# A change to a kernel

A Trainium2 kernel in Tile for eight cores. Each change is traced through the code before it is run; then its result is given, and at the end why.

## The inputs

From the reference program:

~~~python
kernel_name = 'mk_decoder_postln_d1_seqx_r8_08af9e'
~~~

The reference program's inputs, by name, type and shape, before any split over the cores:

~~~text
x: bfloat16 [2, 256, 512]
ctx_4096: bfloat16 [2, 512, 512]
L0_attn_A_log: bfloat16 [512, 16]
L0_attn_D: bfloat16 [512]
L0_attn_x_proj_w: bfloat16 [48, 512]
L0_attn_dt_proj_w: bfloat16 [512, 16]
L0_attn_dt_proj_b: bfloat16 [512]
L0_xattn_Wq: bfloat16 [512, 4096]
L0_xattn_Wk: bfloat16 [512, 1024]
L0_xattn_Wv: bfloat16 [512, 1024]
L0_xattn_Wo: bfloat16 [4096, 512]
L0_xattn_q_norm_w: bfloat16 [128]
L0_xattn_k_norm_w: bfloat16 [128]
L0_ffn_W_gate: bfloat16 [512, 8]
L0_ffn_b_gate: bfloat16 [8]
L0_ffn_W_e: bfloat16 [8, 512, 512]
L0_ffn_b_e: bfloat16 [8, 512]
~~~

## The kernel

This version passes the check below.

~~~python
from concourse import mybir
import concourse.bass as bass
BF = mybir.dt.bfloat16
FH = mybir.dt.float16
F32 = mybir.dt.float32
U32 = mybir.dt.uint32
I32 = mybir.dt.int32
ET = mybir.EngineType
ACT = mybir.ActivationFunctionType
ALU = mybir.AluOpType
RG = [list(range(8))]
def input_shard_spec():
    quad = ("core_b", "hbm")
    return {
        "x": ("core_a", None, None),
        "ctx_4096": ("core_a", None, None),
        "L0_attn_A_log": (quad, None),
        "L0_attn_D": (quad,),
        "L0_attn_dt_proj_w": (quad, None),
        "L0_attn_dt_proj_b": (quad,),
        "L0_xattn_Wq": (None, quad),
        "L0_xattn_Wk": (None, quad),
        "L0_xattn_Wv": (None, quad),
        "L0_xattn_Wo": (quad, None),
    }
BANK = 2048
LIMIT = 3600.0
class Pinned:
    def __init__(self, tc, engine):
        self.tc, self.engine, self.pinning, self.last = tc, engine, True, None
    def __getattr__(self, name):
        fn = getattr(self.engine, name)
        def call(*args, **kwargs):
            ins = fn(*args, **kwargs)
            if self.pinning:
                self.tc.keep_in_program_order(ins)
                if self.last is not None:
                    self.tc.add_manual_dep(
                        ins.ins, self.last.ins.name,
                        mybir.DependencyInfo(mybir.DependencyClass.NoSync, mybir.DependencyReason.DATA),
                        reason="program order")
                self.last = ins
            return ins
        return call
    def release(self):
        self.pinning, self.last = False, None
def kernel(tc, ins, outs):
    nc = tc.nc
    V, S, P, T, SY = (Pinned(tc, e) for e in (nc.vector, nc.scalar, nc.gpsimd, nc.tensor, nc.sync))
    with tc.sbuf_pool(name="cst", bufs=1) as cst, tc.sbuf_pool(name="wrk", bufs=2) as wrk, \
            tc.psum_pool(name="ps", bufs=1) as ps:
        def bank(name, first, n=1, shape=(128, 512), dt=F32):
            return ps.tile(list(shape), dt, name=name, tag="bank%d_%d" % (first, n), bufs=n, offset=first * BANK)
        def misc(name, shape=(128, 512), dt=F32):
            return bank(name, 6, 2, shape, dt)
        def sb(shape, dt, name, tag=None):
            return cst.tile(list(shape), dt, name=name, tag=tag or name, bufs=1)
        def flat(ap):
            return ap.rearrange("p a b -> p (a b)")
        def after(dma, ins_):
            tc.add_manual_dep(dma.ins, ins_.ins.name,
                              mybir.DependencyInfo(mybir.DependencyClass.Sync, mybir.DependencyReason.DATA),
                              reason="load order")
        nc.scalar.preload_act_table_set("natural_log_exp_and_others")
        x_sb = sb([128, 2, 512], BF, "x_sb")
        for t in range(2):
            SY.dma_start(out=x_sb[:, t], in_=ins["x"][0, t * 128:(t + 1) * 128, :])
        xpw = sb([48, 512], BF, "xpw")
        SY.dma_start(out=xpw[:], in_=ins["L0_attn_x_proj_w"][:, :])
        dtw = sb([128, 16], BF, "dtw")
        S.dma_start(out=dtw[:], in_=ins["L0_attn_dt_proj_w"][:, :])
        alog = sb([128, 16], BF, "alog")
        S.dma_start(out=alog[:], in_=ins["L0_attn_A_log"][:, :])
        dtb = sb([1, 128], BF, "dtb")
        S.dma_start(out=dtb[:], in_=ins["L0_attn_dt_proj_b"][:].unsqueeze(0))
        dvec = sb([128, 1], BF, "dvec")
        SY.dma_start(out=dvec[:], in_=ins["L0_attn_D"][:].unsqueeze(1))
        qnw = sb([128, 1], BF, "qnw")
        SY.dma_start(out=qnw[:], in_=ins["L0_xattn_q_norm_w"][:].unsqueeze(1))
        knw = sb([128, 1], BF, "knw")
        SY.dma_start(out=knw[:], in_=ins["L0_xattn_k_norm_w"][:].unsqueeze(1))
        ctx = sb([128, 4, 512], BF, "ctx")
        SY.dma_start(out=ctx[:], in_=ins["ctx_4096"][0].rearrange("(t p) d -> p t d", p=128))
        wk = sb([128, 4, 256], BF, "wk")
        SY.dma_start(out=wk[:], in_=ins["L0_xattn_Wk"].rearrange("(k p) c -> p k c", p=128))
        wv = sb([128, 4, 256], BF, "wv")
        SY.dma_start(out=wv[:], in_=ins["L0_xattn_Wv"].rearrange("(k p) c -> p k c", p=128))
        wq = sb([128, 4, 1024], BF, "wq")
        SY.dma_start(out=wq[:], in_=ins["L0_xattn_Wq"].rearrange("(k p) c -> p k c", p=128))
        wo = sb([128, 8, 512], BF, "wo")
        wg = sb([128, 4, 8], BF, "wg")
        bg = sb([1, 8], BF, "bg")
        be = sb([8, 512], BF, "be")
        we = sb([128, 8, 4, 512], BF, "we")
        def load_expert(e, dep=None):
            d = SY.dma_start(out=we[:, e], in_=ins["L0_ffn_W_e"][e].rearrange("(k p) h -> p k h", p=128))
            if dep is not None:
                after(d, dep)
        load_expert(0)
        load_expert(1)
        onesb = sb([128, 256], BF, "onesb")
        V.memset(onesb[:], 1.0)
        eps5 = sb([128, 1], F32, "eps5")
        V.memset(eps5[:], 1e-5)
        kep = sb([128, 1], F32, "kep")
        V.memset(kep[:], 128e-6)
        kel = sb([128, 1], F32, "kel")
        V.memset(kel[:], 128e-11)
        quart = sb([1, 128], BF, "quart")
        V.memset(quart[:], 0.25)
        qep = sb([4, 1], F32, "qep")
        V.memset(qep[:], 1e-11)
        ident = sb([128, 128], BF, "ident")
        P.memset(ident[:], 1.0)
        P.affine_select(out=ident[:], in_=ident[:], pattern=[[-1, 128]], compare_op=ALU.is_equal,
                        fill=0.0, base=0, channel_multiplier=1)
        e1 = sb([128, 128, 16], FH, "e1")
        for c in range(4):
            P.tensor_copy(e1[:, c * 32:(c + 1) * 32, :],
                          ident[:, c * 32:(c + 1) * 32].unsqueeze(2).to_broadcast([128, 32, 16]))
        da = [sb([128, 8, 130], F32, "da%d" % c) for c in range(2)]
        ub = [[sb([128, 8, 130], FH, "ub%d%d" % (hf, c)) for c in range(2)] for hf in range(2)]
        for c in range(2):
            P.memset(da[c][:, :, 0:2], 0.0)
            P.memset(ub[0][c][:, :, 0:2], 0.0)
            P.memset(ub[1][c][:, :, 0:1], 0.0)
        fold = sb([128, 256], FH, "fold")
        P.memset(fold[:], 1.0)
        P.affine_select(out=fold[:], in_=fold[:], pattern=[[-16, 256]], compare_op=ALU.is_ge,
                        fill=0.0, base=2048, channel_multiplier=1)
        P.affine_select(out=fold[:], in_=fold[:], pattern=[[16, 256]], compare_op=ALU.is_ge,
                        fill=0.0, base=15 - 2048, channel_multiplier=-1)
        def warm(n, first, cols=256):
            w_ps = bank("warm", first, 1, (128, cols))
            for _ in range(n):
                T.matmul(w_ps[:], lhsT=onesb[:, 0:128], rhs=onesb[:, 0:cols], start=True, stop=True)
        warm(8, 5)
        pid = nc.vector.partition_id()
        identh = sb([128, 128], FH, "identh")
        V.tensor_copy(identh[:], ident[:])
        amat = sb([128, 16], F32, "amat")
        S.activation(amat[:], alog[:], ACT.Exp)
        amh = sb([128, 16], FH, "amh")
        S.mul(amh[:], amat[:], -1.0)
        ea = sb([128, 128, 16], FH, "ea")
        def build_ea(eng, c):
            eng.tensor_tensor(ea[:, c * 32:(c + 1) * 32, :],
                              identh[:, c * 32:(c + 1) * 32].unsqueeze(2).to_broadcast([128, 32, 16]),
                              amh[:].unsqueeze(1).to_broadcast([128, 32, 16]), ALU.mult)
        xT_ps = bank("xT_ps", 0, 1, (128, 4, 256), BF)
        xT = sb([128, 4, 256], BF, "xT")
        def turn_x(t):
            for k in range(4):
                T.transpose(xT_ps[:, k, t * 128:(t + 1) * 128], x_sb[:, t, k * 128:(k + 1) * 128], ident[:])
        def take_x(t):
            V.tensor_copy(xT[:, :, t * 128:(t + 1) * 128], xT_ps[:, :, t * 128:(t + 1) * 128])
        dtwT_ps = bank("dtwT_ps", 2, 1, (16, 128), BF)
        dtwT = sb([16, 128], BF, "dtwT")
        w2_ps = bank("w2_ps", 3, 1, (128, 4, 128))
        w2 = sb([128, 4, 128], FH, "w2")
        wp_ps = misc("wp_ps", (128, 4, 48), BF)
        turn_x(0)
        T.transpose(dtwT_ps[:], dtw[:], ident[:])
        S.copy(dtwT[:], dtwT_ps[:])
        turn_x(1)
        take_x(0)
        for k in range(4):
            T.matmul(w2_ps[:, k, :], lhsT=xpw[0:16, k * 128:(k + 1) * 128], rhs=dtwT[:], start=True, stop=True)
        S.copy(w2[:], w2_ps[:])
        take_x(1)
        for k in range(4):
            T.transpose(wp_ps[:, k, :], xpw[:, k * 128:(k + 1) * 128], ident[0:48, 0:48])
        wB = sb([128, 4, 8, 16], BF, "wB")
        wC = sb([128, 4, 8, 16], BF, "wC")
        V.tensor_copy(wB[:], wp_ps[:, :, 16:32].unsqueeze(2).to_broadcast([128, 4, 8, 16]))
        z_ps = bank("z_ps", 5, 1, (128, 256))
        for k in range(4):
            T.matmul(z_ps[:], lhsT=w2[:, k, :], rhs=xT[:, k, :], start=k == 0, stop=False)
        T.matmul(z_ps[:], lhsT=dtb[:], rhs=onesb[0:1, :], start=False, stop=True)
        xo = sb([128, 256], BF, "xo")
        V.tensor_copy(xo[:], xT[:, bass.ds(pid % 4, 1), :].rearrange("p a f -> p (a f)"))
        build_ea(V, 0)
        build_ea(V, 1)
        V.tensor_copy(wC[:], wp_ps[:, :, 32:48].unsqueeze(2).to_broadcast([128, 4, 8, 16]))
        za = sb([128, 256], F32, "za")
        dt = sb([128, 256], FH, "dt")
        u = sb([128, 256], FH, "u")
        def steps(hf):
            r = slice(hf * 128, hf * 128 + 128)
            S.activation(za[:, r], z_ps[:, r], ACT.Abs)
            S.activation(za[:, r], za[:, r], ACT.Exp, scale=-1.0)
            S.activation(za[:, r], za[:, r], ACT.Ln, bias=1.0)
        def steps_v(hf):
            r = slice(hf * 128, hf * 128 + 128)
            V.scalar_tensor_tensor(dt[:, r], z_ps[:, r], 0.0, za[:, r], ALU.max, ALU.add)
            V.tensor_tensor(u[:, r], dt[:, r], xo[:, r], ALU.mult)
        bc_ps = bank("bc_ps", 4, 1, (128, 2, 256))
        def project_bc(i, w):
            for k in range(4):
                T.matmul(bc_ps[:, i, :], lhsT=w[:, k].rearrange("p a b -> p (a b)"), rhs=xT[:, k, :],
                         start=k == 0, stop=k == 3)
        bcs = sb([128, 2, 256], FH, "bcs")
        steps(0)
        project_bc(0, wB)
        project_bc(1, wC)
        steps_v(0)
        S.copy(bcs[:, 0], bc_ps[:, 0])
        steps(1)
        tsl = [slice(hf * 128, hf * 128 + 128) for hf in range(2)]
        da_ps, ub_ps, us, h, hc, y_ps = {}, {}, {}, {}, {}, {}
        def mm_da(hf, c):
            da_ps[hf, c] = ps.tile([128, 1024], F32, name="da_ps", tag="da", bufs=1, offset=0)
            for q in range(8):
                g = c * 8 + q
                T.matmul(da_ps[hf, c][:, q * 128:(q + 1) * 128], lhsT=flat(ea[:, g * 8:(g + 1) * 8, :]),
                         rhs=dt[:, tsl[hf]], start=True, stop=True)
        def mm_ub(hf, c):
            ub_ps[hf, c] = ps.tile([128, 1024], F32, name="ub_ps", tag="ub", bufs=1, offset=2 * BANK)
            for q in range(8):
                g = c * 8 + q
                T.matmul(ub_ps[hf, c][:, q * 128:(q + 1) * 128], lhsT=flat(e1[:, g * 8:(g + 1) * 8, :]),
                         rhs=u[:, tsl[hf]], start=True, stop=True)
        def decay(hf, c):
            S.activation(da[c][:, :, 2:130], da_ps[hf, c][:].rearrange("p (a b) -> p a b", a=8), ACT.Exp)
        def us_copy(hf, c):
            us[hf, c] = wrk.tile([128, 8, 128], FH, name="us")
            S.copy(flat(us[hf, c][:]), ub_ps[hf, c][:])
        def drive(eng, hf, c, direct=False):
            if hf:
                eng.tensor_copy(ub[hf][c][:, :, 1:2], h[0, c][:, :, 129:130])
            src = ub_ps[hf, c][:].rearrange("p (a b) -> p a b", a=8) if direct else us[hf, c][:]
            eng.tensor_tensor(ub[hf][c][:, :, 2:130], src,
                              bcs[:, 0:1, tsl[hf]].to_broadcast([128, 8, 128]), ALU.mult)
        def scan(hf, c):
            h[hf, c] = sb([128, 8, 130], FH, "h%d%d" % (hf, c))
            V.tensor_tensor_scan(flat(h[hf, c][:]), flat(da[c][:]), flat(ub[hf][c][:]), 0.0, ALU.mult, ALU.add)
        def read(eng, hf, c):
            hc[hf, c] = wrk.tile([128, 8, 128], FH, name="hc")
            eng.tensor_tensor(hc[hf, c][:], h[hf, c][:, :, 2:130],
                              bcs[:, 1:2, tsl[hf]].to_broadcast([128, 8, 128]), ALU.mult)
        def mm_y(hf, c):
            if c == 0:
                y_ps[hf] = bank("y_ps", 4, 1, (128, 128))
            for q in range(8):
                g = c * 8 + q
                T.matmul(y_ps[hf][:], lhsT=fold[:, 128 - g * 8:256 - g * 8], rhs=hc[hf, c][:, q, :],
                         start=g == 0, stop=g == 15)
        d1 = sb([128, 1], F32, "d1")
        sg = [sb([128, 8, 128], FH, "sg%d" % hf) for hf in range(2)]
        def exchange1(hf):
            s_own = sb([128, 128], FH, "s_own%d" % hf)
            V.scalar_tensor_tensor(s_own[:], xo[:, tsl[hf]], d1[:], y_ps[hf][:], ALU.mult, ALU.add)
            with tc.collective(replica_groups=RG, shared_outs=[sg[hf][:]], sems=1) as cc:
                (recv,) = cc.sems
                cc.remote_dma_broadcast_einops(sg[hf][:], s_own[:], remote_sem=recv, repeat="R p f -> S p R f")
                cc.wait_inc(recv, 16, acquire=[sg[hf][:]])
        cT = sb([128, 4, 512], BF, "cT")
        cT_ps = {}
        def mm_cT(k):
            cT_ps[k] = misc("cT_ps", (128, 512), BF)
            for t in range(4):
                T.transpose(cT_ps[k][:, t * 128:(t + 1) * 128], ctx[:, t, k * 128:(k + 1) * 128], ident[:])
        def cp_cT(k):
            S.copy(cT[:, k, :], cT_ps[k][:])
        kT = sb([128, 2, 768], FH, "kT")
        ksq = sb([128, 2, 768], BF, "ksq")
        vv = sb([128, 6, 2, 129], BF, "vv")
        rk = sb([128, 6, 2], F32, "rk")
        wqk = sb([128, 1], F32, "wqk")
        gate = sb([128, 1], F32, "gate")
        for c in (2, 3):
            build_ea(P, c)
        P.tensor_tensor(wqk[:], qnw[:], knw[:], ALU.mult)
        wsq = sb([128, 1], F32, "wsq")
        P.tensor_tensor(wsq[:], wqk[:], wqk[:], ALU.mult)
        identf = sb([128, 128], F32, "identf")
        P.tensor_copy(identf[:], ident[:])
        wb = sb([128, 128], F32, "wb")
        P.tensor_copy(wb[:], wsq[:].to_broadcast([128, 128]))
        zrow = sb([1, 258], BF, "zrow")
        P.memset(zrow[:], 0.0)
        mch = sb([128, 1], FH, "mch")
        P.memset(mch[:], 1.0 / 512)
        mcb = sb([128, 1], BF, "mcb")
        P.memset(mcb[:], 1.0 / 512)
        mean1 = sb([128, 128], FH, "mean1")
        P.memset(mean1[:], 1.0 / 512)
        mean1b = sb([128, 128], BF, "mean1b")
        P.memset(mean1b[:], 1.0 / 512)
        qcol = sb([128, 7], BF, "qcol")
        P.memset(qcol[:], 0.0)
        P.memset(qcol[:, 3:4], 1.0 / 128)
        qrow = sb([4, 4, 128], FH, "qrow")
        P.memset(qrow[:], 1.0)
        P.affine_select(out=qrow[:], in_=qrow[:], pattern=[[-1, 4], [0, 128]], compare_op=ALU.is_equal,
                        fill=0.0, base=0, channel_multiplier=1)
        erow = sb([8, 4, 2, 64], BF, "erow")
        P.memset(erow[:], 1.0)
        P.affine_select(out=erow[:], in_=erow[:], pattern=[[-2, 4], [-1, 2], [0, 64]], compare_op=ALU.is_equal,
                        fill=0.0, base=0, channel_multiplier=1)
        sel = sb([128, 2, 2, 2, 16], FH, "sel")
        P.memset(sel[:], 0.0)
        idv = identh[:].rearrange("p (b r t) -> p b r t", b=2, r=4)
        selv = sb([128, 2, 16], FH, "selv")
        P.tensor_add(selv[:], idv[:, :, 0], idv[:, :, 1])
        P.tensor_add(selv[:], selv[:], idv[:, :, 2])
        for hh in range(2):
            P.tensor_add(sel[:, hh, :, hh, :], selv[:], idv[:, :, 3])
        stk = sb([128, 64], FH, "stk")
        P.tensor_add(stk[:], identh[:, 0:64], identh[:, 64:128])
        iota = sb([128, 8], F32, "iota")
        for e in range(8):
            P.memset(iota[:, e:e + 1], float(e))
        for j in range(2):
            P.memset(vv[:, :, j, 128:129], 1.0)
        def warmer(n):
            warm(n, 5)
        def scale_keys(i0, i1, r, bias):
            ks = misc("ks_ps", (128, i1 - i0, 2))
            for i in range(i0, i1):
                for j in range(2):
                    T.matmul(ks[:, i - i0, j:j + 1], lhsT=ksq[:, j, i * 128:(i + 1) * 128],
                             rhs=qcol[:, 3:4], start=True, stop=True)
            S.activation(r[:], ks[:], ACT.Ln, scale=128.0, bias=bias)
            S.activation(rk[:, i0:i1], r[:], ACT.Exp, scale=-0.5, bias=gate[:])
        s4, ssq, xc, vr = {}, {}, {}, {}
        def arrive(hf):
            s4[hf] = sb([128, 4, 128], FH, "s4_%d" % hf)
            cp = V.tensor_copy(s4[hf][:], sg[hf][:, bass.ds((pid // 4) * 4, 4), :])
            return cp
        sm = {}
        def small(name, shape, off):
            if not sm:
                sm[0] = bank("sm_ps", 4)
            return sm[0][0:shape[0], off // 4:off // 4 + shape[1]]
        def mm_mean(hf):
            mu_ps = small("mu_ps", (128, 128), 1024) if hf else misc("mu_ps", (128, 128))
            for k in range(4):
                T.matmul(mu_ps[:], lhsT=mean1[:], rhs=s4[hf][:, k, :], start=k == 0, stop=k == 3)
            mu = wrk.tile([128, 128], FH, name="mu")
            S.copy(mu[:], mu_ps[:])
            return mu
        def centre(hf, mu):
            xc[hf] = sb([128, 4, 128], FH, "xc%d" % hf)
            V.tensor_tensor(xc[hf][:], s4[hf][:], mu[:].unsqueeze(1).to_broadcast([128, 4, 128]), ALU.subtract)
            ssq[hf] = wrk.tile([128, 4, 128], BF, name="ssq")
        def mm_k(j):
            k_ps = misc("k_ps")
            for k in range(4):
                T.matmul(k_ps[:], lhsT=wk[:, k, j * 128:(j + 1) * 128], rhs=cT[:, k, :], start=k == 0, stop=k == 3)
            S.copy(kT[:, j, 0:512], k_ps[:])
        v_ps = {}
        def mm_v(t):
            v_ps[t] = bank("v_ps", 2 + t % 2, 1, (128, 2, 128))
            for k in range(4):
                T.matmul(flat(v_ps[t][:]), lhsT=cT[:, k, t * 128:(t + 1) * 128], rhs=wv[:, k, :],
                         start=k == 0, stop=k == 3)
            S.copy(vv[:, t, :, 0:128], v_ps[t][:])
        mm_ub(0, 0)
        mm_da(0, 0)
        decay(0, 0)
        S.copy(bcs[:, 1], bc_ps[:, 1])
        unsafe = sb([1, 1], I32, "unsafe")
        wm_ps = misc("wm_ps", (128, 128))
        T.matmul(wm_ps[:], lhsT=wb[:], rhs=identf[:], start=True, stop=True)
        wm = sb([128, 1], F32, "wm")
        drive(V, 0, 0, direct=True)
        steps_v(1)
        scan(0, 0)
        mm_ub(0, 1)
        mm_da(0, 1)
        us_copy(0, 1)
        decay(0, 1)
        mm_cT(0)
        mm_ub(1, 0)
        read(P, 0, 0)
        drive(V, 0, 1)
        us_copy(1, 0)
        mm_da(1, 0)
        cp_cT(0)
        scan(0, 1)
        drive(P, 1, 0)
        mm_ub(1, 1)
        us_copy(1, 1)
        decay(1, 0)
        mm_y(0, 0)
        read(V, 0, 1)
        mm_y(0, 1)
        drive(V, 1, 1)
        V.tensor_scalar_add(d1[:], dvec[:], 1.0)
        V.reduce_max(wm[:], wm_ps[:], axis=mybir.AxisListType.X)
        exchange1(0)
        mm_cT(1)
        mm_da(1, 1)
        decay(1, 1)
        cp_cT(1)
        mm_cT(2)
        cp_cT(2)
        mm_cT(3)
        cp_cT(3)
        scan(1, 0)
        read(P, 1, 0)
        mm_k(0)
        cp0 = arrive(0)
        mu0 = mm_mean(0)
        mm_k(1)
        P.tensor_tensor(ksq[:, 0, 0:512], kT[:, 0, 0:512], kT[:, 0, 0:512], ALU.mult)
        P.tensor_tensor(ksq[:, 1, 0:512], kT[:, 1, 0:512], kT[:, 1, 0:512], ALU.mult)
        scan(1, 1)
        mm_y(1, 0)
        centre(0, mu0)
        d = SY.dma_start(out=wo[:], in_=ins["L0_xattn_Wo"].rearrange("(h p) c -> p h c", p=128))
        after(d, cp0)
        load_expert(2)
        qh = sb([128, 2, 2, 4, 128], FH, "qh")
        q_ps, qs, qsq, var_ps = {}, {}, {}, {}
        def mm_q(hf, j, heads=range(4)):
            if heads[0] == 0:
                q_ps[j] = misc("q_ps", (128, 4, 128))
            for hh in heads:
                for k in range(4):
                    T.matmul(q_ps[j][:, hh, :], lhsT=wq[:, k, (4 * j + hh) * 128:(4 * j + hh + 1) * 128],
                             rhs=xc[hf][:, k, :], start=k == 0, stop=k == 3)
        def mm_var(hf):
            ps_ = small("var_ps", (128, 256), 0)
            for k in range(4):
                T.matmul(ps_[0:1, 0:128], lhsT=mcb[:], rhs=ssq[hf][:, k, :], start=k == 0, stop=k == 3)
            for k in range(4):
                T.matmul(ps_[:, 128:129], lhsT=ssq[hf][:, k, :], rhs=mcb[:], start=k == 0, stop=k == 3)
            var_ps[hf] = ps_
        def take_var(hf):
            vr[hf] = sb([1, 128], BF, "vr%d" % hf)
            V.tensor_scalar_mul(vr[hf][:], var_ps[hf][0:1, 0:128], 1e-6)
            ke = sb([128, 1], F32, "ke%d" % hf)
            V.tensor_scalar(ke[:], var_ps[hf][:, 128:129], 128e-6, 128e-11, ALU.mult, ALU.add)
            return ke
        def latent_rs(hf, ke):
            rs = sb([128, 1], F32, "rs%d" % hf)
            S.activation(rs[:], ke[:], ACT.Ln, scale=1 / 128e-6)
            S.activation(rs[:], rs[:], ACT.Exp, scale=-0.5)
            return rs
        def square_q(j):
            qsq[j] = wrk.tile([128, 4, 128], BF, name="qsq")
            S.activation(qsq[j][:], q_ps[j][:], ACT.Square)
        def take_q(j):
            qs[j] = wrk.tile([128, 4, 128], FH, name="qs")
            V.tensor_scalar_mul(qs[j][:], q_ps[j][:], wqk[:])
        rq = {}
        def mm_qn(hf, j, where=None):
            qn_ps = where or misc("qn_ps", (4, 128))
            for hh in range(4):
                T.matmul(qn_ps[:], lhsT=qcol[:, 3 - hh:7 - hh], rhs=qsq[j][:, hh, :], start=hh == 0, stop=False)
            T.matmul(qn_ps[:], lhsT=onesb[0:1, 0:4], rhs=vr[hf][:], start=False, stop=True)
            qn = wrk.tile([4, 128], F32, name="qn")
            S.activation(qn[:], qn_ps[:], ACT.Ln, bias=qep[:])
            rq[j] = wrk.tile([4, 128], FH, name="rq")
            S.activation(rq[j][:], qn[:], ACT.Exp, scale=-0.5)
        def norm_q(hf, j, where=None):
            rq_ps = where or misc("rq_ps", (128, 4, 128))
            for hh in range(4):
                T.matmul(rq_ps[:, hh, :], lhsT=qrow[:, hh, :], rhs=rq[j][:], start=True, stop=True)
            V.tensor_tensor(qh[:, hf, j], qs[j][:], rq_ps[:], ALU.mult)
        def latent_k(hf):
            off = 512 + hf * 128
            k_ps = misc("kl_ps", (128, 2, 128))
            for j in range(2):
                for k in range(4):
                    T.matmul(k_ps[:, j, :], lhsT=wk[:, k, j * 128:(j + 1) * 128], rhs=xc[hf][:, k, :],
                             start=k == 0, stop=k == 3)
            V.tensor_copy(kT[:, :, off:off + 128], k_ps[:])
            V.tensor_tensor(ksq[:, :, off:off + 128], kT[:, :, off:off + 128], kT[:, :, off:off + 128], ALU.mult)
        def latent_v(hf, rs):
            vl_ps = misc("vl_ps", (128, 2, 128))
            for k in range(4):
                T.matmul(flat(vl_ps[:]), lhsT=xc[hf][:, k, :], rhs=wv[:, k, :], start=k == 0, stop=k == 3)
            V.tensor_scalar_mul(vv[:, 4 + hf, :, 0:128], vl_ps[:], rs[:])
        def latent_scale(hf, ke):
            rl = wrk.tile([128, 1, 2], F32, name="rl")
            scale_keys(4 + hf, 5 + hf, rl, ke[:])
        oT = sb([128, 2, 8, 128], FH, "oT")
        o_ps, pts = {}, {}
        def mm_s(hf, j, i):
            s_ps = bank("s_ps", 0, 2)
            T.matmul(s_ps[:], lhsT=kT[:, j, i * 128:(i + 1) * 128],
                     rhs=qh[:, hf, j].rearrange("p a b -> p (a b)"), start=True, stop=True)
            pt = wrk.tile([128, 4, 128], BF, name="pt", bufs=4)
            S.activation(flat(pt[:]), s_ps[:], ACT.Exp, scale=rk[:, i, j:j + 1])
            pts[hf, j, i] = pt
        def mm_o(hf, j, i):
            if i == 0:
                o_ps[hf, j] = ps.tile([128, 2, 512], F32, name="o_ps", tag="o%d" % j, bufs=1,
                                      offset=(2 + 2 * j) * BANK)
                for a in range(2):
                    T.matmul(o_ps[hf, j][:, a, 0:258], lhsT=zrow[:, 0:128], rhs=zrow[:], start=True, stop=False)
            for hh in range(4):
                o = o_ps[hf, j][:, hh // 2, (hh % 2) * 129:(hh % 2) * 129 + 129]
                T.matmul(o, lhsT=pts[hf, j, i][:, hh, :], rhs=vv[:, i, j, :], start=False, stop=i == 5 and hh % 2 == 1)
        def attend(seq):
            prev = None
            for cur in seq:
                mm_s(*cur)
                if prev is not None:
                    mm_o(*prev)
                prev = cur
            return prev
        on = {}
        def normalise(hf, j):
            o = o_ps[hf, j][:, :, 0:258].rearrange("p a (b c) -> p a b c", b=2)
            rd = wrk.tile([128, 2, 2, 1], F32, name="rd")
            V.reciprocal(rd[:], o[:, :, :, 128:129])
            on[hf, j] = wrk.tile([128, 2, 2, 128], FH, name="on")
            for a in range(2):
                V.tensor_tensor(on[hf, j][:, a], o[:, a, :, 0:128], rd[:, a].to_broadcast([128, 2, 128]), ALU.mult)
        def turn(hf, j):
            t_ps = misc("oT_ps", (128, 4, 128), FH)
            for hh in range(4):
                T.transpose(t_ps[:, hh, :], on[hf, j][:, hh // 2, hh % 2, :], identh[:])
            V.tensor_copy(oT[:, hf, 4 * j:4 * j + 4, :], t_ps[:])
        part = sb([128, 2, 512], FH, "part")
        w_ps = {}
        def project(hf, j, heads=range(4)):
            if j == 0 and heads[0] == 0:
                w_ps[hf] = misc("w_ps")
            for hq in (4 * j + hh for hh in heads):
                T.matmul(w_ps[hf][:], lhsT=oT[:, hf, hq, :], rhs=wo[:, hq, :], start=hq == 0, stop=hq == 7)
        S.activation(ssq[0][:], xc[0][:], ACT.Square)
        read(V, 1, 1)
        mm_q(0, 0, range(0, 2))
        mm_y(1, 1)
        V.tensor_scalar(gate[:], wm[:], LIMIT / 128, -1e4, ALU.is_gt, ALU.mult)
        V.tensor_scalar(unsafe[:], wm[0:1, :], LIMIT / 128, None, ALU.is_gt)
        exchange1(1)
        mm_q(0, 0, range(2, 4))
        square_q(0)
        mm_var(0)
        mm_q(0, 1)
        ke0 = take_var(0)
        take_q(0)
        square_q(1)
        mm_qn(0, 0, small("qn_ps", (4, 128), 1536))
        mm_v(0)
        cp1 = arrive(1)
        for e in range(3, 8):
            load_expert(e, cp1 if e == 3 else None)
        SY.dma_start(out=wg[:], in_=ins["L0_ffn_W_gate"].rearrange("(k p) e -> p k e", p=128))
        SY.dma_start(out=bg[:], in_=ins["L0_ffn_b_gate"][:].unsqueeze(0))
        SY.dma_start(out=be[:], in_=ins["L0_ffn_b_e"][:, :])
        rt = sb([128, 4, 2], F32, "rt")
        scale_keys(0, 4, rt, kep[:])
        uns = nc.values_load(unsafe[:], min_val=0, max_val=1)
        mu1 = mm_mean(1)
        take_q(1)
        norm_q(0, 0, bank("rq0_ps", 5, 1, (128, 4, 128)))
        mm_v(1)
        mm_qn(0, 1, small("qn_ps", (4, 128), 1536))
        centre(1, mu1)
        mm_q(1, 0, range(0, 2))
        mm_s(0, 0, 0)
        mm_v(2)
        V.tensor_tensor(ssq[1][:], xc[1][:], xc[1][:], ALU.mult)
        norm_q(0, 1, bank("rq1_ps", 5, 1, (128, 4, 128)))
        mm_q(1, 0, range(2, 4))
        square_q(0)
        mm_s(0, 0, 1)
        mm_v(3)
        mm_var(1)
        mm_o(0, 0, 0)
        take_q(0)
        ke1 = take_var(1)
        mm_q(1, 1, range(0, 2))
        mm_s(0, 0, 2)
        mm_o(0, 0, 1)
        mm_qn(1, 0, small("qn_ps", (4, 128), 1536))
        mm_q(1, 1, range(2, 4))
        square_q(1)
        mm_s(0, 0, 3)
        mm_o(0, 0, 2)
        take_q(1)
        mm_s(0, 1, 0)
        mm_o(0, 0, 3)
        norm_q(1, 0)
        mm_qn(1, 1, small("qn_ps", (4, 128), 1536))
        mm_s(0, 1, 1)
        mm_o(0, 1, 0)
        rs0 = latent_rs(0, ke0)
        latent_k(0)
        mm_s(0, 1, 2)
        mm_o(0, 1, 1)
        norm_q(1, 1)
        latent_v(0, rs0)
        rs1 = latent_rs(1, ke1)
        mm_s(0, 1, 3)
        mm_o(0, 1, 2)
        latent_k(1)
        latent_scale(0, ke0)
        mm_s(0, 0, 4)
        mm_o(0, 1, 3)
        latent_v(1, rs1)
        mm_s(0, 1, 4)
        mm_o(0, 0, 4)
        latent_scale(1, ke1)
        first, second = range(0, 2), range(2, 4)
        mm_s(0, 0, 5)
        mm_o(0, 1, 4)
        mm_s(0, 1, 5)
        mm_o(0, 0, 5)
        mm_s(1, 0, 0)
        normalise(0, 0)
        mm_o(0, 1, 5)
        mm_s(1, 0, 1)
        turn(0, 0)
        normalise(0, 1)
        mm_o(1, 0, 0)
        mm_s(1, 0, 2)
        mm_o(1, 0, 1)
        turn(0, 1)
        mm_s(1, 0, 3)
        project(0, 0, first)
        mm_o(1, 0, 2)
        mm_s(1, 0, 4)
        project(0, 0, second)
        mm_o(1, 0, 3)
        mm_s(1, 0, 5)
        project(0, 1, first)
        mm_o(1, 0, 4)
        mm_s(1, 1, 0)
        project(0, 1, second)
        mm_o(1, 0, 5)
        V.tensor_copy(part[:, 0, :], w_ps[0][:])
        normalise(1, 0)
        own = sb([128, 4, 2, 2, 16], FH, "own")
        for hf in range(2):
            V.tensor_copy(own[:, :, :, hf, :],
                          sg[hf][:].rearrange("p (b k) t -> p k b t", b=2)[:, :, :, bass.ds(pid * 16, 16)])
        mm_s(1, 1, 1)
        mm_o(1, 1, 0)
        turn(1, 0)
        mm_s(1, 1, 2)
        mm_o(1, 1, 1)
        def layer_norm(src, out, name, pieces=1, between=None):
            st = sb([64, 6], F32, "st_" + name)
            V.bn_stats(st[:], src[:])
            mv = sb([64, 2], F32, "mv_" + name)
            V.bn_aggr(mv[:], st[:])
            if between is not None:
                between()
            r = sb([64, 1], F32, "r_" + name)
            S.activation(r[:], mv[:, 1:2], ACT.Ln, bias=eps5[0:64, :])
            S.activation(r[:], r[:], ACT.Exp, scale=-0.5)
            n = 512 // pieces
            for i in range(pieces):
                V.tensor_scalar(out[:, i * n:(i + 1) * n], src[:, i * n:(i + 1) * n], mv[:, 0:1], r[:],
                                ALU.subtract, ALU.mult)
        xr_ps = misc("xr_ps", (64, 512), FH)
        for k in range(4):
            T.transpose(xr_ps[:, k * 128:(k + 1) * 128], own[:, k].rearrange("p a b c -> p (a b c)"), identh[:])
        xr = sb([64, 512], FH, "xr")
        def between():
            mm_s(1, 1, 3)
            mm_o(1, 1, 2)
            mm_s(1, 1, 4)
        layer_norm(xr_ps, xr, "r", 1, between)
        w_ps[1] = misc("wa_ps", (128, 256))
        w_b = bank("wb_ps", 2, 1, (128, 256))
        def project_half(heads, j):
            for c, w in enumerate((w_ps[1], w_b)):
                for hq in (4 * j + hh for hh in heads):
                    T.matmul(w[:], lhsT=oT[:, 1, hq, :], rhs=wo[:, hq, c * 256:(c + 1) * 256],
                             start=hq == 0, stop=hq == 7)
        project_half(first, 0)
        mm_o(1, 1, 3)
        mm_s(1, 1, 5)
        project_half(second, 0)
        mm_o(1, 1, 4)
        mm_o(1, 1, 5)
        o11 = o_ps[1, 1][:, :, 0:258].rearrange("p a (b c) -> p a b c", b=2)
        rd11 = sb([128, 2, 2, 1], F32, "rd11")
        V.reciprocal(rd11[:], o11[:, :, :, 128:129])
        on11 = sb([128, 2, 2, 128], FH, "on11")
        t11 = misc("oT_ps", (128, 4, 128), FH)
        for a in range(2):
            V.tensor_tensor(on11[:, a], o11[:, a, :, 0:128], rd11[:, a].to_broadcast([128, 2, 128]), ALU.mult)
            for b in range(2):
                T.transpose(t11[:, 2 * a + b, :], on11[:, a, b, :], identh[:])
            S.copy(oT[:, 1, 4 + 2 * a:6 + 2 * a, :], t11[:, 2 * a:2 * a + 2, :])
            project_half((first, second)[a], 1)
        S.copy(part[:, 1, 0:256], w_ps[1][:])
        V.tensor_copy(part[:, 1, 256:512], w_b[:])
        for e in (V, S, T, P, SY):
            e.release()
        with tc.If(uns > 0):
            kh = sb([128, 2, 768], FH, "kh", "da1")
            for j in range(2):
                rkb = sb([128, 768], F32, "rkb%d" % j, "ea")
                for a, b in ((0, 512), (512, 768)):
                    kk_ps = misc("kk_ps")
                    T.matmul(kk_ps[:, 0:b - a], lhsT=mean1b[:], rhs=ksq[:, j, a:b], start=True, stop=a == 0)
                    if a:
                        for hf in range(2):
                            T.matmul(kk_ps[:, hf * 128:hf * 128 + 128], lhsT=quart[:], rhs=vr[hf][:],
                                     start=False, stop=True)
                    S.activation(rkb[:, a:b], kk_ps[:, 0:b - a], ACT.Ln, scale=512.0, bias=kel[:] if a else kep[:])
                S.activation(rkb[:], rkb[:], ACT.Exp, scale=-0.5)
                V.tensor_tensor(kh[:, j, :], kT[:, j, :], rkb[:], ALU.mult)
            qflat = qh[:].rearrange("p a b c t -> p (a b c) t")
            oflat = oT[:].rearrange("p a b t -> p (a b) t")
            with tc.For_i(0, 16, 1) as it:
                kv = (it // 4) % 2
                f_ps = ps.tile([128, 1024], F32, name="fs_ps", tag="da", bufs=1, offset=0)
                for a, b in ((0, 512), (512, 768)):
                    T.matmul(f_ps[:, a:b], lhsT=flat(qflat[:, bass.ds(it, 1), :]),
                             rhs=flat(kh[:, bass.ds(kv, 1), a:b]), start=True, stop=True)
                nm = sb([128, 1], F32, "nm")
                V.reduce_max(nm[:], f_ps[:, 0:768], axis=mybir.AxisListType.X, negate=True)
                pq = sb([128, 768], F32, "pq", "e1")
                dn = sb([128, 1], F32, "dn")
                S.activation(pq[:], f_ps[:, 0:768], ACT.Exp, bias=nm[:], accum_out=dn[:])
                V.reciprocal(dn[:], dn[:])
                pb = sb([128, 768], BF, "pb", "x_sb")
                V.tensor_scalar_mul(pb[:], pq[:], dn[:])
                pT_ps = misc("pT_ps", (128, 768), BF)
                for i in range(6):
                    T.transpose(pT_ps[:, i * 128:(i + 1) * 128], pb[:, i * 128:(i + 1) * 128], ident[:])
                pT = sb([128, 768], BF, "pT", "da0")
                V.tensor_copy(pT[:], pT_ps[:])
                fo_ps = misc("fo_ps", (128, 128))
                for i in range(6):
                    T.matmul(fo_ps[:], lhsT=vv[:, i, bass.ds(kv, 1), 0:128].rearrange("p a b -> p (a b)"),
                             rhs=pT[:, i * 128:(i + 1) * 128], start=i == 0, stop=i == 5)
                V.tensor_copy(flat(oflat[:, bass.ds(it, 1), :]), fo_ps[:])
            for hf in range(2):
                for j in range(2):
                    project(hf, j)
                V.tensor_copy(part[:, hf, :], w_ps[hf][:])
        for e in (V, S, T, P, SY):
            e.pinning = True
        rec = sb([128, 2, 512], FH, "rec")
        with tc.collective(replica_groups=RG, shared_outs=[rec[:]], sems=1) as cc:
            (recv,) = cc.sems
            cc.remote_dma_broadcast_einops(rec[:], part[:], remote_sem=recv, rearrange="R (S t) h f -> S (R t) h f")
            cc.wait_inc(recv, 16, acquire=[rec[:]])
        t_ps = bank("t_ps", 5, 1, (64, 512))
        for t in range(2):
            T.matmul(t_ps[:], lhsT=sel[:, t].rearrange("p a b c -> p (a b c)"), rhs=rec[:, t, :],
                     start=t == 0, stop=False)
        T.matmul(t_ps[:], lhsT=identh[0:64, 0:64], rhs=xr[:], start=False, stop=True)
        x2 = sb([64, 512], FH, "x2")
        layer_norm(t_ps, x2, "a", 2)
        f_ps = [bank("f_ps%d" % j, j) for j in range(4)]
        for j in range(4):
            T.matmul(f_ps[j][:], lhsT=erow[:, j].rearrange("p a b -> p (a b)"), rhs=be[:], start=True, stop=False)
        warm(4, 4)
        x2T_ps = misc("x2T_ps", (128, 4, 64), FH)
        for k in range(4):
            T.transpose(x2T_ps[:, k, :], x2[:, k * 128:(k + 1) * 128], identh[0:64, 0:64])
        x2T = sb([128, 4, 2, 64], FH, "x2T")
        V.tensor_copy(x2T[:], x2T_ps[:].unsqueeze(2).to_broadcast([128, 4, 2, 64]))
        lg_ps = misc("lg_ps", (128, 8))
        for k in range(4):
            T.matmul(lg_ps[:], lhsT=flat(x2T[:, k]), rhs=wg[:, k, :], start=k == 0, stop=False)
        T.matmul(lg_ps[:], lhsT=onesb[0:1, 0:128], rhs=bg[:], start=False, stop=True)
        lg = sb([128, 8], F32, "lg")
        V.tensor_copy(lg[:], lg_ps[:])
        top = sb([128, 8], F32, "top")
        ti = sb([128, 8], U32, "ti")
        V.max(top[:], lg[:])
        V.max_index(ti[:], top[:], lg[:])
        tf = sb([128, 2], F32, "tf")
        V.tensor_copy(tf[:], ti[:, 0:2])
        m1 = sb([128, 8], F32, "m1")
        V.tensor_scalar(m1[:], iota[:], tf[:, 0:1], 0.5, ALU.is_equal, ALU.mult)
        m2 = sb([128, 8], F32, "m2")
        V.tensor_scalar(m2[:], iota[:], tf[:, 1:2], 0.5, ALU.is_equal, ALU.mult)
        mj = sb([128, 4], F32, "mj")
        for c in range(2):
            r = slice(64 * c, 64 * c + 64)
            V.tensor_tensor(mj[r, :], m1[r, c:8:2], m2[r, c:8:2], ALU.add)
        fa = sb([128, 4, 512], FH, "fa")
        r_ps = bank("r_ps", 5, 1, (64, 512))
        for j in range(4):
            for k in range(4):
                for c in range(2):
                    T.matmul(f_ps[j][64 * c:64 * c + 64, :], lhsT=x2T[:, k, c, :], rhs=we[:, 2 * j + c, k, :],
                             start=False, stop=k == 3)
            if j == 3:
                V.tensor_scalar(fa[:, j, 0:256], f_ps[j][:, 0:256], 0.0, mj[:, j:j + 1], ALU.max, ALU.mult)
                S.activation(fa[:, j, 256:512], f_ps[j][:, 256:512], ACT.Relu, scale=mj[:, j:j + 1])
            elif j == 1:
                V.tensor_scalar(fa[:, j, :], f_ps[j][:], 0.0, mj[:, j:j + 1], ALU.max, ALU.mult)
            else:
                S.activation(fa[:, j, :], f_ps[j][:], ACT.Relu, scale=mj[:, j:j + 1])
        T.matmul(r_ps[:], lhsT=identh[0:64, 0:64], rhs=x2[:], start=True, stop=False)
        for j in range(4):
            T.matmul(r_ps[:], lhsT=stk[:], rhs=fa[:, j, :], start=False, stop=j == 3)
        o = sb([64, 512], BF, "o")
        layer_norm(r_ps, o, "b")
        gat = sb([128, 4, 512], BF, "gat")
        with tc.collective(replica_groups=RG, shared_outs=[gat[:]], sems=1) as cc:
            (recv,) = cc.sems
            cc.remote_dma_broadcast_einops(gat[:], o[:], remote_sem=recv, repeat="R (h t) f -> S (R t) h f",
                                           sizes={"h": 4})
            cc.wait_inc(recv, 16, acquire=[gat[:]])
        SY.dma_start(out=outs[0].rearrange("b (h p) d -> p (b h) d", p=128), in_=gat[:])
~~~

## The check

Each version is built for the chip and then run in the instruction-level simulator with its race detector on. The run must end, and the outputs must be finite and agree with the reference within bounds. A version can fail by a data race, a semaphore race, a deadlock, NaN or inf, wrong values, a read of memory that it has not written, or a refusal by the build. The simulator fills memory that was never written with NaN and refuses most reads of bytes that still belong to an earlier tile. Tile gives a tile its slot at its first write; tiles of one tag take their slots in the order in which the code first writes them, while other ready work may be reordered; a deadlock over slots is found when the kernel is built. The race detector takes semaphore waits and drains, with what follows from them, as order. Queue order serves between TensorE's matmuls and transposes, except in the row-tile case below; on another engine it does not order a compute instruction's write after an earlier compute instruction's read, whatever the distance. It also counts as data races, when nothing orders them, two engines on one PSUM bank and 32-partition quadrant, reads included; two matmuls from different row tiles of one tiling mode into one bank and quadrant; and two Pool instructions in which different Q7 cores both read or both write the same 16 partitions, the cores being counted from each operand's start partition. A wait on an engine's compute instruction covers its earlier compute instructions. Most reads of SBUF or PSUM bytes last written under another tensor's name are refused, padding included.

## Change 1, to the kernel above

~~~diff
--- before.py
+++ after.py
@@ -340,9 +340,9 @@
             mu = wrk.tile([128, 128], FH, name="mu")
             S.copy(mu[:], mu_ps[:])
             return mu
-        def centre(hf, mu):
+        def centre(hf, mu, eng=V):
             xc[hf] = sb([128, 4, 128], FH, "xc%d" % hf)
-            V.tensor_tensor(xc[hf][:], s4[hf][:], mu[:].unsqueeze(1).to_broadcast([128, 4, 128]), ALU.subtract)
+            eng.tensor_tensor(xc[hf][:], s4[hf][:], mu[:].unsqueeze(1).to_broadcast([128, 4, 128]), ALU.subtract)
             ssq[hf] = wrk.tile([128, 4, 128], BF, name="ssq")
         def mm_k(j):
             k_ps = misc("k_ps")
@@ -361,8 +361,6 @@
         decay(0, 0)
         S.copy(bcs[:, 1], bc_ps[:, 1])
         unsafe = sb([1, 1], I32, "unsafe")
-        wm_ps = misc("wm_ps", (128, 128))
-        T.matmul(wm_ps[:], lhsT=wb[:], rhs=identf[:], start=True, stop=True)
         wm = sb([128, 1], F32, "wm")
         drive(V, 0, 0, direct=True)
         steps_v(1)
@@ -372,6 +370,8 @@
         us_copy(0, 1)
         decay(0, 1)
         mm_cT(0)
+        wm_ps = bank("wm_ps", 5, 1, (128, 128))
+        T.matmul(wm_ps[:], lhsT=wb[:], rhs=identf[:], start=True, stop=True)
         mm_ub(1, 0)
         read(P, 0, 0)
         drive(V, 0, 1)
@@ -380,35 +380,39 @@
         cp_cT(0)
         scan(0, 1)
         drive(P, 1, 0)
+        mm_cT(1)
         mm_ub(1, 1)
         us_copy(1, 1)
         decay(1, 0)
+        mm_cT(2)
+        cp_cT(1)
         mm_y(0, 0)
+        cp_cT(2)
         read(V, 0, 1)
+        mm_cT(3)
+        cp_cT(3)
         mm_y(0, 1)
         drive(V, 1, 1)
         V.tensor_scalar_add(d1[:], dvec[:], 1.0)
         V.reduce_max(wm[:], wm_ps[:], axis=mybir.AxisListType.X)
         exchange1(0)
-        mm_cT(1)
         mm_da(1, 1)
         decay(1, 1)
-        cp_cT(1)
-        mm_cT(2)
-        cp_cT(2)
-        mm_cT(3)
-        cp_cT(3)
+        mm_k(0)
+        mm_k(1)
         scan(1, 0)
-        read(P, 1, 0)
-        mm_k(0)
+        P.tensor_tensor(ksq[:, 0, 0:512], kT[:, 0, 0:512], kT[:, 0, 0:512], ALU.mult)
+        mm_v(0)
+        mm_v(1)
         cp0 = arrive(0)
         mu0 = mm_mean(0)
-        mm_k(1)
-        P.tensor_tensor(ksq[:, 0, 0:512], kT[:, 0, 0:512], kT[:, 0, 0:512], ALU.mult)
+        mm_v(2)
+        mm_v(3)
+        centre(0, mu0, P)
+        S.activation(ssq[0][:], xc[0][:], ACT.Square)
         P.tensor_tensor(ksq[:, 1, 0:512], kT[:, 1, 0:512], kT[:, 1, 0:512], ALU.mult)
         scan(1, 1)
-        mm_y(1, 0)
-        centre(0, mu0)
+        read(V, 1, 0)
         d = SY.dma_start(out=wo[:], in_=ins["L0_xattn_Wo"].rearrange("(h p) c -> p h c", p=128))
         after(d, cp0)
         load_expert(2)
@@ -442,9 +446,12 @@
         def square_q(j):
             qsq[j] = wrk.tile([128, 4, 128], BF, name="qsq")
             S.activation(qsq[j][:], q_ps[j][:], ACT.Square)
-        def take_q(j):
+        def take_q(j, on_act=False):
             qs[j] = wrk.tile([128, 4, 128], FH, name="qs")
-            V.tensor_scalar_mul(qs[j][:], q_ps[j][:], wqk[:])
+            if on_act:
+                S.mul(qs[j][:], q_ps[j][:], wqk[:])
+            else:
+                V.tensor_scalar_mul(qs[j][:], q_ps[j][:], wqk[:])
         rq = {}
         def mm_qn(hf, j, where=None):
             qn_ps = where or misc("qn_ps", (4, 128))
@@ -523,53 +530,47 @@
                 w_ps[hf] = misc("w_ps")
             for hq in (4 * j + hh for hh in heads):
                 T.matmul(w_ps[hf][:], lhsT=oT[:, hf, hq, :], rhs=wo[:, hq, :], start=hq == 0, stop=hq == 7)
-        S.activation(ssq[0][:], xc[0][:], ACT.Square)
         read(V, 1, 1)
-        mm_q(0, 0, range(0, 2))
+        mm_q(0, 0)
+        square_q(0)
+        take_q(0, True)
+        mm_var(0)
+        mm_y(1, 0)
         mm_y(1, 1)
         V.tensor_scalar(gate[:], wm[:], LIMIT / 128, -1e4, ALU.is_gt, ALU.mult)
         V.tensor_scalar(unsafe[:], wm[0:1, :], LIMIT / 128, None, ALU.is_gt)
+        ke0 = take_var(0)
         exchange1(1)
-        mm_q(0, 0, range(2, 4))
-        square_q(0)
-        mm_var(0)
+        mm_qn(0, 0, small("qn_ps", (4, 128), 1536))
         mm_q(0, 1)
-        ke0 = take_var(0)
-        take_q(0)
         square_q(1)
-        mm_qn(0, 0, small("qn_ps", (4, 128), 1536))
-        mm_v(0)
+        take_q(1, True)
+        norm_q(0, 0, bank("rq0_ps", 5, 1, (128, 4, 128)))
+        rt = sb([128, 4, 2], F32, "rt")
+        scale_keys(0, 4, rt, kep[:])
+        mm_qn(0, 1, small("qn_ps", (4, 128), 1536))
+        uns = nc.values_load(unsafe[:], min_val=0, max_val=1)
+        norm_q(0, 1, bank("rq1_ps", 5, 1, (128, 4, 128)))
+        mm_s(0, 0, 0)
         cp1 = arrive(1)
         for e in range(3, 8):
             load_expert(e, cp1 if e == 3 else None)
         SY.dma_start(out=wg[:], in_=ins["L0_ffn_W_gate"].rearrange("(k p) e -> p k e", p=128))
         SY.dma_start(out=bg[:], in_=ins["L0_ffn_b_gate"][:].unsqueeze(0))
         SY.dma_start(out=be[:], in_=ins["L0_ffn_b_e"][:, :])
-        rt = sb([128, 4, 2], F32, "rt")
-        scale_keys(0, 4, rt, kep[:])
-        uns = nc.values_load(unsafe[:], min_val=0, max_val=1)
         mu1 = mm_mean(1)
-        take_q(1)
-        norm_q(0, 0, bank("rq0_ps", 5, 1, (128, 4, 128)))
-        mm_v(1)
-        mm_qn(0, 1, small("qn_ps", (4, 128), 1536))
+        mm_s(0, 0, 1)
+        mm_o(0, 0, 0)
         centre(1, mu1)
-        mm_q(1, 0, range(0, 2))
-        mm_s(0, 0, 0)
-        mm_v(2)
         V.tensor_tensor(ssq[1][:], xc[1][:], xc[1][:], ALU.mult)
-        norm_q(0, 1, bank("rq1_ps", 5, 1, (128, 4, 128)))
-        mm_q(1, 0, range(2, 4))
+        mm_q(1, 0)
         square_q(0)
-        mm_s(0, 0, 1)
-        mm_v(3)
+        mm_s(0, 0, 2)
+        mm_o(0, 0, 1)
         mm_var(1)
-        mm_o(0, 0, 0)
         take_q(0)
         ke1 = take_var(1)
         mm_q(1, 1, range(0, 2))
-        mm_s(0, 0, 2)
-        mm_o(0, 0, 1)
         mm_qn(1, 0, small("qn_ps", (4, 128), 1536))
         mm_q(1, 1, range(2, 4))
         square_q(1)
@@ -698,7 +699,7 @@
                     if a:
                         for hf in range(2):
                             T.matmul(kk_ps[:, hf * 128:hf * 128 + 128], lhsT=quart[:], rhs=vr[hf][:],
-                                     start=False, stop=True)
+                                     start=False, stop=hf == 1)
                     S.activation(rkb[:, a:b], kk_ps[:, 0:b - a], ACT.Ln, scale=512.0, bias=kel[:] if a else kep[:])
                 S.activation(rkb[:], rkb[:], ACT.Exp, scale=-0.5)
                 V.tensor_tensor(kh[:, j, :], kT[:, j, :], rkb[:], ALU.mult)
@@ -739,6 +740,7 @@
             (recv,) = cc.sems
             cc.remote_dma_broadcast_einops(rec[:], part[:], remote_sem=recv, rearrange="R (S t) h f -> S (R t) h f")
             cc.wait_inc(recv, 16, acquire=[rec[:]])
+        warm(9, 4)
         t_ps = bank("t_ps", 5, 1, (64, 512))
         for t in range(2):
             T.matmul(t_ps[:], lhsT=sel[:, t].rearrange("p a b c -> p (a b c)"), rhs=rec[:, t, :],
@@ -749,7 +751,7 @@
         f_ps = [bank("f_ps%d" % j, j) for j in range(4)]
         for j in range(4):
             T.matmul(f_ps[j][:], lhsT=erow[:, j].rearrange("p a b -> p (a b)"), rhs=be[:], start=True, stop=False)
-        warm(4, 4)
+        warm(8, 4)
         x2T_ps = misc("x2T_ps", (128, 4, 64), FH)
         for k in range(4):
             T.transpose(x2T_ps[:, k, :], x2[:, k * 128:(k + 1) * 128], identh[0:64, 0:64])
~~~

### Trace

1. The hunks, in order.
   - `centre` gains `eng=V`.
   - `wm_ps` leaves `misc` (tag `bank6_2`) for bank 5 (tag `bank5_1`), and its matmul moves after `mm_cT(0)`.
   - `mm_cT(1..3)` and their copies move ahead of `exchange1(0)`.
   - `mm_k` moves up, and all four `mm_v` (banks 2 and 3) move before `scan(1, 1)`.
   - `centre(0)` goes to Pool; the `ssq[0]` square moves up to follow it.
   - `read(1,0)` goes to Vector, after `scan(1,1)`; `mm_y(1,0)` leaves its early place.
   - `take_q` gains an ACT form.
   - The query block is reordered: `mm_var(0)` (tag `bank4_1`, through `small`) now stands above `mm_y(1, 0)`.
   - `scale_keys`, `norm_q`, `mm_s` and `mm_o` are reordered.
   - A `stop` flag changes in the fallback branch.
   - `warm(9, 4)` is added, and `warm(4, 4)` becomes `warm(8, 4)`.

2. Bank 5. Its tiles, in order, are the first `warm`, `z_ps`, `wm_ps`, `rq0_ps`, `rq1_ps`. `wm_ps` needs `z_ps` released. The last readers of `z_ps` are `steps(1)` on ACT and `steps_v(1)` on Vector, the latter before `scan(0, 0)`. Neither depends on a later TensorE instruction, so the matmul can proceed. `V.reduce_max(wm[:], wm_ps[:], ...)` ends the tile long before `rq0_ps`. `wb` and `identf` are written by Pool earlier in the code. No wait runs backwards.

3. The `misc` slots, two of them, A and B. `wp_ps` has A, cT0 B, cT1 A, cT2 B, cT3 A, k0 B, k1 A, mu0 B, q(0,0) A. cT2 needs `cp_cT(0)`, which ACT issues before `us_copy(1, 1)`. That copy needs `mm_ub(1,1)`, which precedes cT2 on TensorE. cT3 needs `cp_cT(1)`, behind `decay(1, 0)`; that needs `scan(0,0)` and `mm_da(1,0)`, both earlier. k0 needs `cp_cT(2)`, and k1 `cp_cT(3)`. Every wait points to an earlier instruction.

4. The `v_ps` tiles in banks 2 and 3 overlay the `ub` tag. The last `ub` tile, (1,1), is read by `us_copy(1, 1)`, which ACT issues well before. `mm_v(2)` needs the ACT copy from `mm_v(0)`, which precedes the mean copy on ACT. This closes.

5. `centre(0, mu0, P)`: are the operands legal on Pool? `s4`, `mu` and `xc` are FH tiles in SBUF, 128 partitions starting at 0, so each Q7 core keeps its own 16 partitions. The Trainium skill's PSUM page bars GpSimd from PSUM, and none of these is there. `ssq[0]` is written by ACT from `xc[0]` before `mm_var(0)` reads it. `S.mul(qs[j][:], q_ps[j][:], wqk[:])` reads PSUM on ScalarE with a per-partition scale, which the ScalarE page allows.

6. The `hc` tag, two buffers. The writes are (0,0) on Pool, (0,1), (1,0) and (1,1) on Vector. (1,0) needs `mm_y(0, 0)`, and (1,1) needs `mm_y(0, 1)`; both precede `exchange1(0)`. No trouble here.

7. Bank 4, tag `bank4_1`, one buffer. Which tiles take it, and in what order? `bc_ps` is first, then `y_ps[0]` at `mm_y(0, 0)`. Next, `small` makes its tile lazily: `if not sm: sm[0] = bank("sm_ps", 4)`, then returns slices of that one tile for good. `mm_mean(0)` does not call it, since `small(...) if hf else misc(...)` takes `misc` at hf = 0. So the first caller is `mm_var(0)`.

8. In the changed block the code reads `mm_q(0, 0)`, `square_q(0)`, `take_q(0, True)`, `mm_var(0)`, `mm_y(1, 0)`, `mm_y(1, 1)`. Hence `sm_ps` is first written by `mm_var(0)`, after `y_ps[0]` is released by `exchange1(0)`. Then `mm_y(1, 0)`, with c == 0, runs `y_ps[hf] = bank("y_ps", 4, 1, (128, 128))`: a second tile of the same tag and offset. It needs `sm_ps` released. In the earlier version `mm_y(1, 0)` stood before the first `small`, so `y_ps[1]` came and went before `sm_ps`.

9. When is `sm_ps` released? Only after all its accessors. These include `take_var(0)`, but also `mm_qn(0, 0, small("qn_ps", ...))` and `mm_qn(0, 1, small(...))`, then `mm_mean(1)`, `mm_var(1)`, `take_var(1)` and the `mm_qn(1, ...)` calls. All those matmuls stand after `mm_y(1, 0)` on TensorE, which is pinned by `keep_in_program_order`. So `mm_y(1, 0)` waits for the release, and the release waits for matmuls queued behind it.

10. Could reordering dissolve the cycle? Take `mm_mean(1)` alone: it writes `sm_ps` from `s4[1]`, which `arrive(1)` copies from `sg[1]`, which the exchange fills from `s_own1`, computed in `exchange1(1)` out of `y_ps[1]`. So a use of `sm_ps` depends by data on `y_ps[1]`, while `y_ps[1]` needs the slot of `sm_ps`. The tag has `bufs=n` with n = 1, so there is no second slot. The cycle stands on every schedule.

11. The remaining places, briefly. `warm(9, 4)` and `warm(8, 4)` take bank 4, whose attention tile `o1` is over by then. The changed `stop=hf == 1` marks only the last matmul of the group; the PSUM page says `last_mm` has no observable effect. `norm_q(0, 0)` in bank 5 follows the `wm_ps` reader. None of these is met before step 10.

12. Weighing: the one fault found is the slot cycle on bank 4 between `sm_ps` and `y_ps[1]`. It needs no particular timing and involves two tiles of a one-buffer tag. Slots are settled when the kernel is built, so the forecast is a deadlock reported there, before any race or value could be seen.

Verdict before the run: it deadlocks (chance of passing: 3 in 100).

### Result

The version deadlocked.

~~~text
concourse.bass_interp.DeadlockException: Deadlock detected!
Tile y_ps_559 (needed by I-560, InstMatmult from kernel.py::34) is waiting for a slot of tag 'bank4_1' of pool 'ps' (bufs=1); all of that tag's slots are held by sm_ps_550.
If the tiles on a line above must be live at the same time, raise bufs= for their tag or give some of them another tag.
If tiles on the same bytes must be live at the same time, give one of them other bytes, for example with offset= or a larger ring window.
Core 0, ins I-561, InstMatmult from kernel.py::34 deadlocked waiting for instruction I-560, InstMatmult from kernel.py::34 to start in instruction I-561
Core 0, ins I-562, InstMatmult from kernel.py::34 deadlocked waiting for instruction I-561, InstMatmult from kernel.py::34 to start in instruction I-562
~~~

## Trying a fix

Steps 8 to 10 found this: `y_ps_559`, needed by I-560, is `y_ps[1]`; `sm_ps_550` holds the only `bank4_1` slot. `mm_var(0)` opened it. The early variance needs other bytes: bank 5 is idle between `wm_ps` and `rq0_ps`, so the new order can stay.

~~~diff
--- before.py
+++ after.py
@@ -427,5 +427,5 @@
                              rhs=xc[hf][:, k, :], start=k == 0, stop=k == 3)
         def mm_var(hf):
-            ps_ = small("var_ps", (128, 256), 0)
+            ps_ = small("var_ps", (128, 256), 0) if hf else bank("var_ps", 5, 1, (128, 256))
             for k in range(4):
                 T.matmul(ps_[0:1, 0:128], lhsT=mcb[:], rhs=ssq[hf][:, k, :], start=k == 0, stop=k == 3)
~~~

`sm_ps` is now first written by `mm_qn(0, 0)`, after `exchange1(1)` has read `y_ps[1]`. The bank 5 variance waits for `reduce_max` on `wm_ps`, and `take_var(0)` ends it before `rq0_ps`; both readers stand earlier on Vector. No bank is added. The remaining risk is a second fault in the widely reordered query, key and attention instructions, which the deadlock kept from running; their slot order appears to close. Chance of passing: 86 in 100.

The patched version passed the check.

The run confirms that the slot cycle is gone and that the reordered kernel passes; the patched version was not run on a chip. The patch cures the fault and keeps the early variance and the rest of the change. It gives up some freedom in bank 5, where `rq0_ps` now also waits for `take_var(0)`. Moving `mm_var(0)` and `take_var(0)` behind `exchange1(1)` would be another place to mend, at the cost of the early variance; no run tested it.

## Why change 1 failed

The deciding rule has three parts: the code gives the tag `bank4_1` one slot (`bufs=n`, n = 1), tiles of one tag are first written in code order, and Tile frees a slot only after the tile's last accessor. Change 1 put the first write of `sm_ps` before that of `y_ps[1]`, while later uses of `sm_ps` stand behind `y_ps[1]`. The first kernel was protected because `mm_y(1, 0)`, `mm_y(1, 1)` and `exchange1(1)` all preceded its first `small` call, the one in `mm_var(0)`.

On a chip. The build stops while the instructions are being ordered, so no program exists and nothing reaches a chip.

The trace in hindsight. Steps 8 and 9 decided it, and step 10 showed that the data path through `exchange1(1)` closes the cycle even without the queue order.

The list in step 2 is incomplete: the `o1` tiles reach into bank 5 as well, and `t_ps` and `r_ps` take its tag later; none of them touches the outcome.

The trace named no second fault, and none appeared. The pass of the patched version leaves the moves in steps 2 to 6 and 11 unobjected to by the check, though no run tested any of them alone.

To carry over. When an edit reorders calls that draw tiles from one tag, in PSUM or in SBUF, list the first write and last use of each tile in the new order and count the tiles that must be live together against the tag's slots. Take special care with a lazily created tile that is kept for many later uses, as `small` does here.
